# A change to a kernel

A Trainium2 kernel in raw Bass. Each change is traced through the code before it is run; then its result is given, and at the end why.

## The inputs

From the reference program:

~~~python
kernel_name = 'mk_perceiver_d2_seqx_r8_6a43cc'
~~~

The reference program's inputs, by name, type and shape:

~~~text
x: float32 [32, 64, 128]
ctx_1024: float32 [32, 1601, 128]
mask_Bx1xSxS2_if1: int32 [32, 1, 64, 1601]
L0_xattn_Wq: float32 [128, 128]
L0_xattn_Wk: float32 [128, 128]
L0_xattn_Wv: float32 [128, 128]
L0_xattn_gru_wih: float32 [384, 128]
L0_xattn_gru_whh: float32 [384, 128]
L0_xattn_gru_bih: float32 [384]
L0_xattn_gru_bhh: float32 [384]
L0_xattn_slot_norm_w: float32 [128]
L0_xattn_input_norm_w: float32 [128]
L0_attn_q_proj: float32 [128, 32]
L0_attn_k_proj: float32 [128, 32]
L0_ffn_gate_weight: float32 [8, 128]
L0_ffn_ln_gamma: float32 [128]
L0_ffn_ln_beta: float32 [128]
L0_ffn_wi: float32 [8, 128, 512]
L0_ffn_wo: float32 [8, 512, 128]
L0_ffn_conf_w1: float32 [64, 128]
L0_ffn_conf_b1: float32 [64]
L0_ffn_conf_w2: float32 [1, 64]
L0_ffn_conf_b2: float32 [1]
L0_ffn_comp_w: float32 [1, 128]
L0_ffn_comp_b: float32 [1]
L1_xattn_Wq: float32 [128, 128]
L1_xattn_Wk: float32 [128, 128]
L1_xattn_Wv: float32 [128, 128]
L1_xattn_Wo: float32 [128, 128]
L1_xattn_bo: float32 [128]
L1_attn_Wq: float32 [128, 128]
L1_attn_Wk: float32 [128, 128]
L1_attn_Wv: float32 [128, 256]
L1_attn_Wg: float32 [128, 256]
L1_attn_Wo: float32 [256, 128]
L1_attn_g_norm_w: float32 [32]
L1_ffn_gate_w: float32 [128, 8]
L1_ffn_ew1: float32 [8, 128, 256]
L1_ffn_ew2: float32 [8, 128, 256]
L1_ffn_ew3: float32 [8, 256, 128]
L1_ffn_sw1: float32 [128, 256]
L1_ffn_sw2: float32 [128, 256]
L1_ffn_sw3: float32 [256, 128]
~~~

## The kernel

This version passes the check below. Parts that the changes do not touch are left out, as marked.

~~~python
import concourse.bass as bass
from concourse import mybir
from contextlib import ExitStack
fp32 = mybir.dt.float32
bf16 = mybir.dt.bfloat16
i32 = mybir.dt.int32
ALU = mybir.AluOpType
ACT = mybir.ActivationFunctionType
AX = mybir.AxisListType
B, S, D, M = 32, 64, 128, 1601
T = B * S // 128
NC_ = -(-M // 128)
# ... lines 13 to 15 left out
class Chain:
    def __init__(self, eng, sem, per_turn=0, turn=None):
        self.eng, self.sem, self.n, self.per_turn, self.turn = eng, sem, 0, per_turn, turn
    def __call__(self, instruction):
        self.n += 1
        instruction.then_inc(self.sem, 1)
        at = self.n if self.turn is None else self.turn * self.per_turn + self.n
        self.eng.wait_ge(self.sem, at)
# ... lines 24 to 27 left out
class Memory:
# ... lines 29 to 31 left out
    def sb(self, name, shape, dt=fp32):
        return self.ctx.enter_context(self.nc.sbuf_tensor(f"{self.tag}_{name}", shape, dt))
    def ps(self, name, shape=(128, 512), dt=fp32):
        return self.ctx.enter_context(self.nc.psum_tensor(f"{self.tag}_{name}", list(shape), dt))
    def sem(self, name):
        self.sems.append(self.nc.alloc_semaphore(f"{self.tag}_{name}"))
        return self.sems[-1]
# ... lines 39 to 41 left out
class NormSems:
    def __init__(self, m):
        self.variance, self.rstd, self.shift = m.sem("ln_variance"), m.sem("ln_rstd"), m.sem("ln_shift")
        self.normed_dve, self.normed_act, self.transposed = m.sem("ln_normed_dve"), m.sem("ln_normed_act"), m.sem("ln_transposed")
        self.xnt_dve, self.xnt_act = m.sem("ln_xnt_dve"), m.sem("ln_xnt_act")
# ... lines 47 to 96 left out
def norm_block(nc, c, tag, fetch):
    with ExitStack() as ctx:
# ... lines 99 to 101 left out
        s, own = NormSems(m), m.sem("dve_own")
# ... lines 103 to 122 left out
def setup_stage(nc, c, p, keys):
    with ExitStack() as ctx:
# ... lines 125 to 130 left out
        loaded, x_loaded, zeroed, wk_scaled, folded = (m.sem(n) for n in ("loaded", "x_loaded", "zeroed", "wk_scaled", "folded"))
        own = m.sem("dve_own")
        loads = [(wq, p["L0_xattn_Wq"]), (wk, p["L0_xattn_Wk"]), (wv, p["L0_xattn_Wv"]), (wih, p["wihT"]),
                 (c.whhT, p["whhT"]), (bih, p["bih3"]), (bhh, p["bhh3"]), (ws, p["ws_col"]), (wp, p["wp_col"])]
        with nc.Block() as block:
            @block.sync
            def _(sp):
# ... lines 138 to 141 left out
                for l in range(4):
                    sp.wait_ge(keys.zeroed, l + 1)
# ... lines 144 to 148 left out
            def _(pool):
                nc.gpsimd.memset(c.ones[:, :], 1.0)
                nc.gpsimd.memset(c.half[:, :], -0.5)
                nc.gpsimd.memset(c.ident[:, :], 0.0).then_inc(zeroed, 1)
                pool.wait_ge(zeroed, 1)
                nc.gpsimd.affine_select(out=c.ident[:, :], in_=c.ident[:, :], compare_op=ALU.not_equal, fill=1.0,
                                        base=0, pattern=[[-1, 128]], channel_multiplier=1).then_inc(zeroed, 1)
                pool.wait_ge(zeroed, 2)
            @block.vector
            def _(dve):
# ... lines 159 to 167 left out
                nc.vector.tensor_scalar(c.mq[:, :], mq_ps[:, 0:128], ws[:, 0:1], float(D) ** -0.5, ALU.mult, ALU.mult)
# ... lines 169 to 174 left out
class SlotKeys:
    def __init__(self, nc, m, ctx_dram, ctxT_dram):
        self.nc, self.ctx_dram, self.ctxT_dram = nc, ctx_dram, ctxT_dram
        self.pn = [[m.sb(f"pn{l}{b}", [128, NC_, D + 1]) for b in range(2)] for l in range(4)]
        self.pT = [[m.sb(f"ctxT{l}{b}", [128, NC_ * 128]) for b in range(2)] for l in range(4)]
        self.rows_loaded = [[m.sem(f"ctx_loaded{l}{b}") for b in range(2)] for l in range(4)]
        self.turned_loaded = [m.sem(f"ctxT_loaded{l}") for l in range(4)]
        self.zeroed = m.sem("zeroed")
    def clear(self, dve):
        for l in range(4):
            for b in range(2):
                self.nc.vector.memset(self.pT[l][b][:, M:NC_ * 128], 0.0)
                last = self.nc.vector.memset(self.pn[l][b][:, FULL, 0:D], 0.0)
            last.then_inc(self.zeroed, 1)
# ... lines 189 to 191 left out
    def load_rows(self, sp, p, l):
        for b in range(2):
            rows = self.ctx_dram[2 * p + b, :, :]
            sp.dma_start(self.pn[l][b][:, 0:FULL, 0:D], rows[0:128 * FULL, :].rearrange("(c p) d -> p c d", p=128)).then_inc(self.rows_loaded[l][b], 16)
            sp.dma_start(self.pn[l][b][0:TAIL, FULL, 0:D], rows[128 * FULL:M, :]).then_inc(self.rows_loaded[l][b], 16)
def slot_attention_stage(nc, c, keys):
    R, L, NB = 3, 4, 2
# ... lines 199 to 201 left out
    with ExitStack() as ctx:
# ... lines 203 to 206 left out
        col = [[m.sb(f"col{l}{b}", [128, 3, NC_]) for b in range(NB)] for l in range(L)]
        sq = [m.sb(f"ctx_sq{b}", [128, NC_, D]) for b in range(NB)]
# ... lines 209 to 217 left out
        squared, meansq, rstd, normed, slots_in, out_turned, added = (m.sem(n) for n in (
            "ctx_squared", "ctx_meansq", "ctx_rstd", "ctx_norms", "slots_in", "out_turned", "x_added"))
        (sl_sq, q_nat, sl_meansq, sl_rstd, q_scaled, q_turned, q_ready, scored, centred, scaled, exped, slot_sum, weight, attn,
         summed, u_inv, u_scaled, u_turned, u_ready, gates, rz, n_in, n_out, slots) = (m.sem(n) for n in (
# ... lines 222 to 224 left out
        own = m.sem("dve_own")
# ... lines 226 to 240 left out
        with nc.Block() as block:
# ... lines 242 to 250 left out
            def _(pool):
                def norms(p, l, b):
# ... lines 253 to 255 left out
                    nc.gpsimd.tensor_tensor(pn[l][b][:, :, D:D + 1], ms[l][b][:, 1, :].unsqueeze(2), ms[l][b][:, 2, :].unsqueeze(2), ALU.mult).then_inc(normed, 1)
# ... lines 257 to 265 left out
                def weigh(s, b):
                    l = s % L
                    pool.wait_ge(slot_sum, NB * s + b + 1)
                    nc.gpsimd.tensor_tensor(col[l][b][:, 2, :], col[l][b][:, 1, :], ms[l][b][:, 2, :], ALU.mult).then_inc(weight, 1)
                    pool.wait_ge(weight, NB * s + b + 1)
                    nc.gpsimd.tensor_tensor(e[l][b][:, :, :], e[l][b][:, :, :], bc(col[l][b][:, 2, :], S), ALU.mult).then_inc(attn, 1)
# ... lines 272 to 285 left out
            def _(act):
                def prepare(p, l, b):
# ... lines 288 to 290 left out
                    nc.scalar.activation(sq[b][:, :, :], pn[l][b][:, :, 0:D], ACT.Square).then_inc(squared, 1)
# ... lines 292 to 303 left out
                def scale_update(t):
                    act.wait_ge(u_inv, t + 1)
                    nc.scalar.activation(un[:, :], U[t % 2][:, 0:D], ACT.Copy, scale=sc[t % L][:, 3:4]).then_inc(u_scaled, 1)
# ... lines 307 to 316 left out
                act.wait_ge(slots_in, 1)
# ... lines 318 to 323 left out
                for s in range(STEPS + 3):
# ... lines 325 to 335 left out
                    if ahead and round_of(s + 1) == 0:
                        act.wait_ge(slots_in, pair_of(s + 1) + 1)
# ... lines 338 to 350 left out
            def _(dve):
                def prepare(p, l, b, link):
                    dve.wait_ge(squared, turn_of[p, b])
                    link(nc.vector.tensor_reduce(out=ms[l][b][:, 0, :], in_=sq[b][:, :, :], op=ALU.add, axis=AX.X))
                    nc.vector.tensor_scalar(ms[l][b][:, 1, :], ms[l][b][:, 0, :], 1.0 / D, EPS, ALU.mult, ALU.add).then_inc(meansq, 1)
                def begin(s):
                    p = pair_of(s)
                    nc.vector.tensor_copy(slots_of(s)[:, :], c.XNT[:, 128 * p:128 * p + 128]).then_inc(slots_in, 1)
                def centre(s, b, link):
# ... lines 360 to 362 left out
                    link(nc.vector.tensor_reduce(out=col[l][b][:, 0, :], in_=view, op=ALU.max, axis=AX.X))
                    nc.vector.tensor_tensor(e[l][b][:, :, :], view, bc(col[l][b][:, 0, :], S), ALU.subtract).then_inc(centred, 1)
                def total(s, b, link):
                    l = s % L
                    dve.wait_ge(exped, NB * s + b + 1)
                    link(nc.vector.tensor_reduce(out=col[l][b][:, 0, :], in_=e[l][b][:, :, :], op=ALU.add, axis=AX.X))
                    nc.vector.reciprocal(col[l][b][:, 1, :], col[l][b][:, 0, :]).then_inc(slot_sum, 1)
                def finish(t):
                    p = pair_of(t)
                    dve.wait_ge(out_turned, p + 1)
                    nc.vector.tensor_tensor(c.X[:, p, :], G[:, 0:128], c.X[:, p, :], ALU.add).then_inc(added, 1)
                def query(s):
                    dve.wait_ge(q_nat, s + 1)
                    nc.vector.tensor_scalar(sc[s % L][:, 0:1], QB[:, 128:129], 1.0 / D, EPS, ALU.mult, ALU.add).then_inc(sl_meansq, 1)
                def invert(t, link):
                    g = t % L
                    dve.wait_ge(summed, t + 1)
                    link(nc.vector.tensor_scalar(sc[g][:, 2:3], U[t % 2][:, D:D + 1], EPS, None, ALU.add))
# ... lines 381 to 423 left out
            def _(pe):
# ... lines 425 to 436 left out
                def sums(s):
# ... lines 438 to 443 left out
                    for ch in range(NC_):
                        h = 128 if ch < FULL else TAIL
                        for b in range(NB):
                            last = nc.tensor.matmul(U[s % 2][S * b:S * b + S, 0:D + 1], e[l][b][0:h, ch, :],
# ... lines 448 to 452 left out
                def gate(t):
                    pe.wait_ge(u_ready, t + 1)
                    if t > 0:
                        pe.wait_ge(n_in, t)
                        if round_of(t - 1) == R - 1:
                            pe.wait_ge(added, pair_of(t - 1) + 1)
# ... lines 459 to 484 left out
                    if 0 <= t < STEPS:
                        turn_update(t)
                    if v >= 0 and round_of(v) == R - 1:
                        turn_out(v)
                    if 1 <= s <= STEPS:
                        sums(s - 1)
                    if ahead:
                        flip_query(s + 1)
                    if 0 <= t < STEPS:
                        gate(t)
def linear_attention_stage(nc, c, p):
    E = 32
    with ExitStack() as ctx:
        m = Memory(nc, ctx, "la")
        wq, wk = m.sb("wq", [128, E]), m.sb("wk", [128, E])
        qe, ke, kv = m.sb("q_expT", [E, T * 128]), m.sb("k_exp", [128, T, E]), m.sb("kv", [E, B, D + 1])
        z = m.sb("z", [128, 2, T])
        loaded, q_mm, q_exp, k_mm, k_exp, kv_mm, kv_out, num_mm, ones_set, done = (m.sem(n) for n in (
            "loaded", "q_projected", "q_exp", "k_projected", "k_exp", "kv_summed", "kv_copied", "numerators", "ones_set", "added"))
        own = m.sem("dve_own")
        def fetch(sp):
            sp.dma_start(wq[:, :], p["L0_attn_q_proj"]).then_inc(loaded, 16)
            sp.dma_start(wk[:, :], p["L0_attn_k_proj"]).then_inc(loaded, 16)
        norm_block(nc, c, "n1", fetch)
        bank = [m.ps(f"bank{q}") for q in range(8)]
        PER = 3
        SETS = [(t, min(PER, T - t)) for t in range(0, T, PER)]
        with nc.Block() as block:
            @block.tensor
            def _(pe):
                pe.wait_ge(loaded, 32)
                for t in range(T):
                    last = nc.tensor.matmul(bank[4][:, E * t:E * t + E], c.XNT[:, 128 * t:128 * t + 128], wk[:, :], start=True, stop=True)
                last.then_inc(k_mm, 1)
                for q in range(4):
                    nc.tensor.matmul(bank[q][0:E, :], wq[:, :], c.XNT[:, 512 * q:512 * q + 512], start=True, stop=True).then_inc(q_mm, 1)
                pe.wait_ge(k_exp, 1)
                for b in range(B):
                    q, h, o = 2 * (b // 8) + b % 2, 64 * (b % 2), 128 * (b // 2 % 4)
                    if q < 4 and b % 8 < 2:
                        pe.wait_ge(q_exp, q + 1)
                    last = nc.tensor.matmul(bank[q][0:E, o:o + 128], ke[h:h + 64, b // 2, :],
                                            c.XN[h:h + 64, b // 2, :], start=True, stop=True)
                    if b % 8 >= 6:
                        last.then_inc(kv_mm, 1)
                for n, (t0, k) in enumerate(SETS):
                    pe.wait_ge(kv_out, 9)
                    for t in range(t0, t0 + k):
                        for b in (2 * t, 2 * t + 1):
                            h, o = 64 * (b % 2), (D + 1) * (t - t0)
                            last = nc.tensor.matmul(bank[n][h:h + 64, o:o + D + 1], qe[:, 64 * b:64 * b + 64], kv[:, b, :], start=True, stop=True)
                    last.then_inc(num_mm, 1)
            @block.scalar
            def _(act):
                act.wait_ge(k_mm, 1)
                nc.scalar.activation(ke[:, :, :], bank[4][:, 0:T * E].rearrange("p (t e) -> p t e", e=E), ACT.Exp).then_inc(k_exp, 1)
                for q in range(4):
                    act.wait_ge(q_mm, q + 1)
                    nc.scalar.activation(qe[:, 512 * q:512 * q + 512], bank[q][0:E, :], ACT.Exp).then_inc(q_exp, 1)
            @block.vector
            def _(dve):
                link = Chain(dve, own)
                nc.vector.memset(kv[:, :, D:D + 1], 1.0).then_inc(kv_out, 1)
                for q in range(8):
                    dve.wait_ge(kv_mm, q + 1)
                    b0 = 8 * (q // 2) + q % 2
                    nc.vector.tensor_copy(kv[:, b0:b0 + 7:2, 0:D], bank[q][0:E, :].rearrange("p (b d) -> p b d", d=D)).then_inc(kv_out, 1)
                for n, (t0, k) in enumerate(SETS):
                    dve.wait_ge(num_mm, n + 1)
                    sums = bank[n][:, 0:k * (D + 1)].rearrange("p (t d) -> p t d", d=D + 1)[:, :, D]
                    link(nc.vector.tensor_scalar(z[:, 0, t0:t0 + k], sums, 1e-8, None, ALU.add))
                    link(nc.vector.reciprocal(z[:, 1, t0:t0 + k], z[:, 0, t0:t0 + k]))
                    for t in range(t0, t0 + k):
                        o = (D + 1) * (t - t0)
                        last = nc.vector.scalar_tensor_tensor(out=c.X[:, t, :], in0=bank[n][:, o:o + D], scalar=z[:, 1, t:t + 1],
                                                              in1=c.X[:, t, :], op0=ALU.mult, op1=ALU.add)
                last.then_inc(done, 1)
def capacity_moe_stage(nc, c, p):
    X8, I, CAP = 8, 512, 256
    J, SL = I // 128, CAP // 128
# ... lines 565 to 571 stand in the diff
        tokT = m.sb("tokT", [128, T * 128])
# ... lines 573 to 611 stand in the diff
                nc.gpsimd.iota(rev[:, :], pattern=[[-1, X8]], base=X8, channel_multiplier=0, allow_small_or_imprecise_dtypes=True)
                nc.gpsimd.iota(offs[:, :], pattern=[[CAP, X8]], base=0, channel_multiplier=0, allow_small_or_imprecise_dtypes=True).then_inc(const, 1)
# ... lines 614 to 631 stand in the diff
                dve.wait_ge(zeroed, 32)
                norm_dve(nc, dve, link, c.XN, TK, norm, s)
                dve.wait_ge(loaded, 32)
                for q in range(4):
                    dve.wait_ge(s.transposed, q + 1)
                    nc.vector.tensor_scalar(tokT[:, 512 * q:512 * q + 512], bank[q][:, :], ln[:, 0:1], ln[:, 1:2], ALU.mult, ALU.add).then_inc(s.xnt_dve, 1)
                dve.wait_ge(logit, 1)
                dve.wait_ge(const, 2)
                link(nc.vector.tensor_copy(lg[:, :, :], bank[4][:, 0:T * X8].rearrange("p (t e) -> p t e", e=X8)))
                link(nc.vector.tensor_reduce(out=col[:, 0, :], in_=lg[:, :, :], op=ALU.max, axis=AX.X))
                link(nc.vector.tensor_tensor(w1[:, :, :], lg[:, :, :], bc(col[:, 0, :], X8), ALU.subtract))
                nc.vector.tensor_scalar(w2[:, :, :], w1[:, :, :], 0.0, None, ALU.is_equal).then_inc(chose, 1)
                dve.wait_ge(chose, 1)
                rev_all = rev[:, :].unsqueeze(1).to_broadcast([128, T, X8])
                link(nc.vector.tensor_tensor(w2[:, :, :], w2[:, :, :], rev_all, ALU.mult))
                link(nc.vector.tensor_reduce(out=col[:, 1, :], in_=w2[:, :, :], op=ALU.max, axis=AX.X))
                nc.vector.tensor_tensor(oh[:, :, :], w2[:, :, :], bc(col[:, 1, :], X8), ALU.is_equal).then_inc(chose, 1)
                dve.wait_ge(expd, 1)
                link(nc.vector.tensor_reduce(out=col[:, 2, :], in_=w1[:, :, :], op=ALU.add, axis=AX.X))
                link(nc.vector.reciprocal(col[:, 3, :], col[:, 2, :]))
                dve.wait_ge(ranked, 1)
                src, dst = w1, w2
                link(nc.vector.memset(src[:, 0:1, :], 0.0))
                link(nc.vector.tensor_copy(src[:, 1:T, :], bank[5][:, 128:128 + (T - 1) * X8].rearrange("p (t e) -> p t e", e=X8)))
                k = 1
                while k < T:
                    nc.vector.tensor_copy(dst[:, 0:k, :], src[:, 0:k, :])
                    link(nc.vector.tensor_tensor(dst[:, k:T, :], src[:, k:T, :], src[:, 0:T - k, :], ALU.add))
                    src, dst, k = dst, src, 2 * k
                link(nc.vector.tensor_tensor(dst[:, :, :], bank[5][:, 0:128].rearrange("p (t e) -> p t e", e=X8), src[:, :, :], ALU.add))
                link(nc.vector.tensor_tensor(dst[:, :, :], dst[:, :, :], oh[:, :, :], ALU.mult))
                link(nc.vector.tensor_reduce(out=col[:, 4, :], in_=dst[:, :, :], op=ALU.add, axis=AX.X))
                link(nc.vector.tensor_scalar(col[:, 5, :], col[:, 4, :], float(CAP), None, ALU.is_lt))
                link(nc.vector.tensor_tensor(col[:, 3, :], col[:, 3, :], col[:, 5, :], ALU.mult))
                link(nc.vector.tensor_tensor(src[:, :, :], oh[:, :, :], offs[:, :].unsqueeze(1).to_broadcast([128, T, X8]), ALU.mult))
                link(nc.vector.tensor_reduce(out=col[:, 6, :], in_=src[:, :, :], op=ALU.add, axis=AX.X))
# ... lines 668 to 686 stand in the diff
            @block.scalar
            def _(act):
                act.wait_ge(zeroed, 32)
                norm_act(nc, act, c.XN, TK, norm, s)
                act.wait_ge(chose, 1)
                nc.scalar.activation(w1[:, :, :], w1[:, :, :], ACT.Exp).then_inc(expd, 1)
                for e in range(X8):
                    for j in range(J):
                        n = J * e + j
                        act.wait_ge(up, n + 1)
                        if e >= 2 and j == 0:
                            act.wait_ge(down, e - 1)
                        nc.scalar.activation(H[e % 2][:, j, :], bank[n % 4][:, 0:CAP], ACT.Gelu).then_inc(act_out, 1)
            @block.tensor
            def _(pe):
                transpose_pe(nc, pe, TK, bank, c.ident, s)
                pe.wait_ge(s.xnt_dve, 4)
                for t in range(T):
                    last = nc.tensor.matmul(bank[4][:, X8 * t:X8 * t + X8], tokT[:, 128 * t:128 * t + 128], gw[:, :], start=True, stop=True)
                last.then_inc(logit, 1)
                pe.wait_ge(chose, 2)
                oh2 = oh[:, :, :].rearrange("p t e -> p (t e)")
                nc.tensor.matmul(bank[5][:, 0:128], before[:, :], oh2, start=True, stop=True)
                nc.tensor.matmul(bank[5][:, 128:256], c.ones[:, :], oh2, start=True, stop=True).then_inc(ranked, 1)
                pe.wait_ge(back, 16)
                for q in range(4):
                    for j in range(4):
                        last = nc.tensor.transpose(bank[q][:, 128 * j:128 * j + 128], DS[:, 4 * q + j, :], c.ident[:, :])
                    last.then_inc(turned, 1)
                pe.wait_ge(w_loaded, 32)
                pe.wait_ge(dt_out, 4)
                for e in range(X8):
                    for j in range(J):
                        n = J * e + j
                        if n >= 4:
                            pe.wait_ge(act_out, n - 3)
                        nc.tensor.matmul(bank[n % 4][:, 0:CAP], wi[:, e, 128 * j:128 * j + 128], DT[:, CAP * e:CAP * e + CAP],
                                         start=True, stop=True).then_inc(up, 1)
                    pe.wait_ge(act_out, J * e + J)
                    if e >= 2:
                        pe.wait_ge(eo, e - 1)
                    for k in range(SL):
                        for j in range(J):
                            last = nc.tensor.matmul(bank[6 + e % 2][:, D * k:D * k + D], H[e % 2][:, j, 128 * k:128 * k + 128], wo[:, e, j, :],
                                                    start=(j == 0), stop=(j == J - 1))
                    last.then_inc(down, 1)
def masked_attention_stage(nc, c, p):
    H, DH, MASKED = 16, 8, -1e30
    NP, F = H // 2, 2 * DH
    PARTS_Q, PARTS_K = (0, 0, 1, 1, 0, 2), (0, 1, 0, 1, 2, 0)
    ROWS = F * len(PARTS_Q)
    PIECES = [(512 * w, min(512, M - 512 * w)) for w in range(4)]
    K_AT, V_AT = (0, 3, 6, 9), (7, 9, 11, 13)
    TURN_ROWS, FIRST = 3, 6
    WEIGH_AT = {FIRST + 5: (0, 1, 2, 3), FIRST + 9: (4, 5, 6, 7), FIRST + 14: (8, 9, 10, 11, 12)}
    SUMS_AT = FIRST + 14 - 16 + 1
    OUT1, OUT2 = 8, 12
    NE = 8
    STACKED = 16 * len(PARTS_K)
    with ExitStack() as ctx:
        m = Memory(nc, ctx, "ma")
        wq, wk, wv, wo, bo = (m.sb(n, [128, 128]) for n in ("wq", "wk", "wv", "wo", "bo"))
        QT = OT = c.XN[:, :, :].rearrange("p t d -> p (t d)")
        cT = [m.sb(f"ctxT{k}", [128, M]) for k in range(2)]
        KP, KR = m.sb("k_parts", [128, 3, M], bf16), m.sb("k_rest", [128, M])
        KF = [m.sb(f"k_stack{k}", [128, NP * M], bf16) for k in range(2)]
        KS = [flat[:, :].rearrange("p (n m) -> p n m", n=NP) for flat in KF]
        QR = m.sb("q_stack", [ROWS, NP, B * S], bf16)
        Q = [m.sb(f"q_blocks{k}", [128, NP, 2 * S], bf16) for k in range(2)]
        V = [m.sb(f"v{k}", [128, NC_, NP, F + 1]) for k in range(2)]
        mraw = m.sb("mask_raw", [128, M], i32)
        mb = [m.sb(f"mask_bias{k}", [128, M], bf16) for k in range(2)]
        masked = [m.sb(f"masked_scores{k}", [128, 512], bf16) for k in range(2)]
        ET = [m.sb(f"eT{k}", [128, 512]) for k in range(NE)]
        mx = m.sb("mx", [128, 4, 4])
        mw = m.sb("max_terms", [128, 4, 4])
        mp = mw[:, :, :].rearrange("p j t -> p (j t)").bitcast(bf16).rearrange("p (j t h) -> p j t h", j=4, h=2)[:, :, 1:4, 1]
        Osb, On, rden, acc = m.sb("sums_sb", [128, 256]), m.sb("out_norm", [128, 128]), m.sb("rden", [128, NP]), m.sb("acc", [128, S])
        blk2, blkq, eye2 = m.sb("blk2", [128, 2]), m.sb("blkq", [128, 2]), m.sb("eye2", [128, S])
        identb, eyes = m.sb("identb", [128, 128], bf16), m.sb("eyes", [128, 8, S], bf16)
        Qparts = KF[1][:, 0:3 * B * S].rearrange("p (t q) -> p t q", t=3)
        (w_loaded, const, q_mm, q_out, q_rest, q_split, q_stacked, mask_ready, q_ready, scored, maxed, max_ready, rows_mm, rows_ready,
         scored2, exped, weighed, o_read, o_turned, o_normed, o_back, o_done, projected, kh_out, k_out, split, v_out,
         out_mm, added, mask_loaded, bank_zero) = (m.sem(n) for n in (
            "w_loaded", "const", "q_projected", "q_scaled", "q_rest", "q_split", "q_stacked", "mask_ready", "q_ready", "scored", "maxed",
            "max_ready", "max_rows_mm", "max_rows", "scoredT", "exped", "weighed", "o_read", "o_turned", "o_normed",
            "o_back", "o_done", "projected", "kh_out", "k_out", "k_split", "v_out", "out_projected", "added", "mask_loaded", "bank_zero"))
        pool_own, ones_set = m.sem("pool_own"), m.sem("ones_set")
        ctx_loaded = [m.sem(f"ctx_loaded{k}") for k in range(2)]
        stacked = [m.sem(f"k_stacked{a}") for a in range(2)]
        own = m.sem("dve_own")
        UNITS = 2 * B
        def chunks_at(u, r):
            for back in (1, 2):
                ch = r + 16 * (back - 1) - FIRST
                if 0 <= u - back < UNITS and 0 <= ch < NC_:
                    yield u - back, ch
        def weighed_at(u, r):
            for back in (1, 2):
                if 0 <= u - back < UNITS:
                    for ch in WEIGH_AT.get(r + 16 * (back - 1), ()):
                        yield u - back, ch
# ... lines 789 to 791 left out
        def load_ctx(sp, b, k):
            sp.dma_start(cT[k][:, :], p["ctxT"][bass.ds(b, 1), :, :].rearrange("a d m -> (a d) m")).then_inc(ctx_loaded[k], 16)
        def load_mask(sp, b):
            rows = p["mask"][bass.ds(b, 1), :, :].rearrange("a s m -> (a s) m")
            for h in range(2):
                sp.dma_start(mraw[64 * h:64 * h + 64, :], rows).then_inc(mask_loaded, 16)
# ... lines 798 to 807 left out
        OB, PB, MB = m.ps("sums"), m.ps("proj"), m.ps("misc")
        with nc.Block() as block:
# ... lines 810 to 818 left out
            def _(pool):
# ... lines 820 to 822 left out
                nc.gpsimd.memset(eye2[:, :], 0.0).then_inc(const, 1)
# ... lines 824 to 826 left out
                for dst, k, step, base in fills:
                    pool.wait_ge(const, n)
                    nc.gpsimd.affine_select(out=dst[:, :], in_=dst[:, :], compare_op=ALU.not_equal, fill=1.0, base=-base,
                                            pattern=[[-step, k]], channel_multiplier=1).then_inc(const, 1)
                    n += 1
                half_rows = DH * len(PARTS_K)
                pool.wait_ge(const, n)
                nc.gpsimd.affine_select(out=blkq[:, :], in_=blkq[:, :], compare_op=ALU.is_gt, fill=0.0, base=1,
                                        pattern=[[-half_rows, 2]], channel_multiplier=1).then_inc(const, 1)
                pool.wait_ge(const, n + 1)
                nc.gpsimd.affine_select(out=blkq[:, :], in_=blkq[:, :], compare_op=ALU.is_gt, fill=0.0, base=half_rows,
                                        pattern=[[half_rows, 2]], channel_multiplier=-1).then_inc(const, 1)
                pool.wait_ge(const, n + 2)
                nc.gpsimd.tensor_copy(eyes[0:S, :, :], eye2[0:S, :].unsqueeze(1).to_broadcast([S, 8, S])).then_inc(const, 1)
                nc.gpsimd.tensor_copy(identb[:, :], c.ident[:, :]).then_inc(const, 1)
# ... lines 842 to 847 left out
            def _(act):
                for q in range(4):
                    act.wait_ge(q_mm, q + 1)
                    nc.scalar.activation(QT[:, 512 * q:512 * q + 512], (S1 + S2)[q][:, :], ACT.Copy, scale=float(DH) ** -0.5).then_inc(q_out, 1)
# ... lines 852 to 866 left out
        with nc.Block() as block:
# ... lines 868 to 891 left out
            def _(pool):
# ... lines 893 to 897 left out
                def prepare(b, k):
# ... lines 899 to 902 left out
                    q = QR[:, :, bass.ds(64 * b, S)].unsqueeze(2).to_broadcast([ROWS, NP, 2, S])
# ... lines 904 to 995 left out
            def _(dve):
# ... lines 997 to 1000 left out
                def slot(u, link):
# ... lines 1002 to 1004 left out
                    for r in range(16):
# ... lines 1006 to 1013 left out
                        if a == 1 and b >= 1 and r == OUT1:
                            dve.wait_ge(o_turned, b)
                            turned = MB[:, 0:256].rearrange("p (n f) -> p n f", f=32)
                            link(nc.vector.reciprocal(rden[:, :], turned[:, :, F]))
                            nc.vector.tensor_tensor(On[:, :].rearrange("p (n f) -> p n f", f=F), turned[:, :, 0:F], bc(rden[:, :], F), ALU.mult).then_inc(o_normed, 1)
# ... lines 1019 to 1023 left out
                    if u < UNITS:
                        dve.wait_ge(maxed, 16 * u + 16)
                        nc.vector.tensor_reduce(out=mw[:, :, 0], in_=mx[:, :, :], op=ALU.max, axis=AX.X)
                        link(nc.vector.tensor_reduce(out=mp[:, :, 0], in_=mx[:, :, :], op=ALU.max, axis=AX.X, negate=True))
                        with nc.allow_low_precision(reason="the three parts of the maximum are bf16, their sums fp32"):
                            link(nc.vector.tensor_reduce(out=mp[:, :, 1], in_=mw[:, :, 0:2], op=ALU.add, axis=AX.X, negate=True))
                            nc.vector.tensor_reduce(out=mp[:, :, 2], in_=mw[:, :, 0:3], op=ALU.add, axis=AX.X, negate=True).then_inc(max_ready, 1)
# ... lines 1031 to 1036 left out
            def _(act):
# ... lines 1038 to 1051 left out
                def rows(v):
# ... lines 1053 to 1065 left out
                def slot(u):
                    b, a = u // 2, u % 2
                    for r in range(16):
# ... lines 1069 to 1072 left out
                        if 1 <= u <= UNITS and r == TURN_ROWS:
                            rows(u - 1)
# ... lines 1075 to 1084 left out
        with nc.Block() as block:
# ... lines 1086 to 1092 left out
            def _(dve):
                nc.vector.tensor_tensor(c.X[:, :, :], c.X[:, :, :], bo[:, :].unsqueeze(1).to_broadcast([128, T, D]), ALU.add).then_inc(added, 1)
                dve.wait_ge(added, 1)
                for q in range(4):
                    dve.wait_ge(out_mm, q + 1)
                    nc.vector.tensor_tensor(c.X[:, 4 * q:4 * q + 4, :], (S1 + S2)[q][:, :].rearrange("p (t d) -> p t d", d=D), c.X[:, 4 * q:4 * q + 4, :], ALU.add).then_inc(added, 1)
def retention_stage(nc, c, p):
    NH, DQ, DV = 8, 16, 32
    HH, NG = 2, 4
    with ExitStack() as ctx:
# ... lines 1103 to 1113 left out
        (loaded, qk_mm, roped, blocked, vg_mm, v_out, g_act, g_out, s_mm, p_out, o_mm, o_sq, o_ms, o_rs, o_done, t_mm, t_act, y_mm, added, own, half_set) = (
            m.sem(n) for n in ("loaded", "qk_projected", "roped", "q_blocked", "vg_projected", "v_out", "gate_tanh", "gate_out", "scored", "decayed",
                               "o_summed", "o_squared", "o_meansq", "o_rstd", "o_done", "turned", "turned_out", "y_projected", "added", "dve_own", "half_set"))
# ... lines 1117 to 1199 left out
        with nc.Block() as block:
# ... lines 1201 to 1224 left out
            def _(dve):
# ... lines 1226 to 1228 left out
                for n in range(4):
                    part = slice(4 * NH * n, 4 * NH * n + 4 * NH)
                    dve.wait_ge(o_sq, 2 * n + 2)
                    link(nc.vector.tensor_reduce(out=ms[:, 0, part], in_=sq[:, 1024 * n:1024 * n + 1024].rearrange("p (h d) -> p h d", d=DV), op=ALU.add, axis=AX.X))
# ... lines 1233 to 1240 left out
        with nc.Block() as block:
# ... lines 1242 to 1263 left out
            def _(dve):
                for q in range(4):
                    dve.wait_ge(y_mm, q + 1)
                    xs = c.X[:, 4 * q:4 * q + 4, :]
                    nc.vector.tensor_tensor(xs, bank[4 + q][:, :].rearrange("p (t d) -> p t d", d=D), xs, ALU.add).then_inc(added, 1)
def top2_moe_stage(nc, c, p):
    X8, H = 8, 256
    J, Q = H // 128, 4
    N = X8 + 1
    with ExitStack() as ctx:
        m = Memory(nc, ctx, "tm")
        w1, w2, w3 = m.sb("w1", [128, N, H]), m.sb("w2", [128, N, H]), m.sb("w3", [128, N, J, D])
        gw = m.sb("gate", [128, X8])
        lg, a1, a2, o1, o2 = (m.sb(n, [128, T, X8]) for n in ("logits", "work1", "work2", "first", "second"))
        col, wt = m.sb("col", [128, 8, T]), m.sb("weights", [128, T, N])
        rev = m.sb("rev", [128, X8])
        SIL = [m.sb(f"silu{k}", [128, 512]) for k in range(3)]
        G = [m.sb(f"hidden{k}", [128, J, 512]) for k in range(3)]
        g_loaded, w_loaded, rev_set, logit, expd, shifted, weighed, up, silu, gated, down, added, own = (m.sem(n) for n in (
            "g_loaded", "w_loaded", "rev_set", "logits", "exp", "shifted", "weighed", "up", "silu", "gated", "down", "added", "dve_own"))
        def fetch(sp):
            sp.dma_start(gw[:, :], p["gate1"]).then_inc(g_loaded, 16)
            for e in range(N):
                src = [p[n][e] for n in ("ew1", "ew2", "ew3")] if e < X8 else [p[n] for n in ("sw1", "sw2", "sw3")]
# ... lines 1288 to 1292 left out
        with nc.Block() as block:
            @block.gpsimd
            def _(pool):
                nc.gpsimd.iota(rev[:, :], pattern=[[-1, X8]], base=X8, channel_multiplier=0, allow_small_or_imprecise_dtypes=True).then_inc(rev_set, 1)
            @block.tensor
            def _(pe):
                pe.wait_ge(g_loaded, 16)
                for t in range(T):
                    last = nc.tensor.matmul(bank[6][:, X8 * t:X8 * t + X8], c.XNT[:, 128 * t:128 * t + 128], gw[:, :], start=True, stop=True)
                last.then_inc(logit, 1)
                def rise(e, q):
                    for j in range(J):
# ... lines 1305 to 1309 left out
                        last.then_inc(up, 1)
                def fall(e, q):
                    n = e * Q + q
                    pe.wait_ge(gated, J * n + J)
                    if n >= 2:
                        pe.wait_ge(added, n - 1)
# ... lines 1316 to 1321 left out
                    last.then_inc(down, 1)
# ... lines 1323 to 1332 left out
            def _(act):
                act.wait_ge(shifted, 1)
                nc.scalar.activation(col[:, 3, :], col[:, 2, :], ACT.Exp).then_inc(expd, 1)
                for n in range(N * Q * J):
                    act.wait_ge(up, n + 1)
# ... lines 1338 to 1341 left out
            def _(dve):
                link = Chain(dve, own)
                rev_all = rev[:, :].unsqueeze(1).to_broadcast([128, T, X8])
                dve.wait_ge(logit, 1)
                link(nc.vector.tensor_copy(lg[:, :, :], bank[6][:, 0:T * X8].rearrange("p (t e) -> p t e", e=X8)))
                dve.wait_ge(rev_set, 1)
                def best(src, top, onehot):
                    link(nc.vector.tensor_reduce(out=col[:, top, :], in_=src, op=ALU.max, axis=AX.X))
                    link(nc.vector.tensor_tensor(a1[:, :, :], src, bc(col[:, top, :], X8), ALU.is_equal))
                    link(nc.vector.tensor_tensor(a1[:, :, :], a1[:, :, :], rev_all, ALU.mult))
                    link(nc.vector.tensor_reduce(out=col[:, 7, :], in_=a1[:, :, :], op=ALU.max, axis=AX.X))
                    link(nc.vector.tensor_tensor(onehot, a1[:, :, :], bc(col[:, 7, :], X8), ALU.is_equal))
# ... lines 1354 to 1357 left out
                nc.vector.tensor_tensor(col[:, 2, :], col[:, 1, :], col[:, 0, :], ALU.subtract).then_inc(shifted, 1)
                dve.wait_ge(expd, 1)
                link(nc.vector.tensor_scalar(col[:, 4, :], col[:, 3, :], 1.0, None, ALU.add))
                link(nc.vector.reciprocal(col[:, 5, :], col[:, 4, :]))
                link(nc.vector.tensor_tensor(col[:, 6, :], col[:, 5, :], col[:, 3, :], ALU.mult))
                nc.vector.tensor_tensor(o1[:, :, :], o1[:, :, :], bc(col[:, 5, :], X8), ALU.mult)
                link(nc.vector.tensor_tensor(o2[:, :, :], o2[:, :, :], bc(col[:, 6, :], X8), ALU.mult))
                nc.vector.tensor_tensor(wt[:, :, 0:X8], o1[:, :, :], o2[:, :, :], ALU.add)
                nc.vector.memset(wt[:, :, X8:N], 1.0).then_inc(weighed, 1)
# ... lines 1367 to 1372 left out
                def collect(e, q):
                    n = e * Q + q
                    dve.wait_ge(down, n + 1)
# ... lines 1376 to 1378 left out
                    last.then_inc(added, 1)
                    if n >= 1:
                        dve.wait_ge(added, n)
# ... lines 1382 to 1390 left out
def store_stage(nc, c, out):
    with ExitStack() as ctx:
        m = Memory(nc, ctx, "st")
        stored = m.sem("stored")
        with nc.Block() as block:
            @block.sync
            def _(sp):
                sp.dma_start(out.rearrange("b s d -> (b s) d").rearrange("(t p) d -> p t d", p=128), c.X[:, :, :]).then_inc(stored, 16)
                sp.wait_ge(stored, 16)
def perceiver(nc, p, out):
    with ExitStack() as ctx:
        m = Memory(nc, ctx, "c")
        c = Common()
        c.X, c.XN, c.XNT = m.sb("X", [128, T, D]), m.sb("XN", [128, T, D]), m.sb("XNT", [128, T * 128])
# ... lines 1405 to 1417 left out
def rotary_tables(np):
# ... lines 1419 to 1427 left out
    head = (row[:, None] // DQ % 2 == np.arange(2)[None, :]) * float(DQ) ** -0.5
# ... lines 1429 to 1431 left out
def by_feature(w):
    return w.T.reshape(D, 2, 4, D // 8).transpose(0, 1, 3, 2).reshape(D, D)
def kernel(**inputs):
# ... lines 1435 to 1460 left out
    for name, v in laid.items():
        v = np.ascontiguousarray(v)
        arrays["in_" + name] = v
        p[name] = nc.dram_tensor("in_" + name, v.shape, mybir.dt.from_np(v.dtype), kind="ExternalInput").ap()
    out = nc.dram_tensor("out", (B, S, D), fp32, kind="ExternalOutput").ap()
# ... lines 1466 to 1468 left out
~~~

## The check

Each version is built for the chip and then run in the instruction-level simulator with its race detector on. The run must end, and the outputs must be finite and agree with the reference within bounds. A version can fail by a data race, a semaphore race, a deadlock, NaN or inf, wrong values, a read of memory that it has not written, or a refusal by the build. The simulator fills memory that was never written with NaN and refuses most reads of bytes that still belong to an earlier tile.

## Change 1, to the kernel above

~~~diff
--- before.py
+++ after.py
@@ -565,7 +565,8 @@
     TRASH = X8 * CAP
     with ExitStack() as ctx:
         m = Memory(nc, ctx, "cm")
-        TK, DS, DT = m.sb("tokens", [128, T, D]), m.sb("dispatched", [128, T, D]), m.sb("dispatchedT", [128, T * 128])
+        TKI, DSI, DT = m.sb("tokens", [128, T, D + 1]), m.sb("dispatched", [128, T, D + 1]), m.sb("dispatchedT", [128, T * 128])
+        TK, DS = TKI[:, :, 0:D], DSI[:, :, 0:D]
         wi, wo = m.sb("wi", [128, X8, I]), m.sb("wo", [128, X8, J, D])
         H = [m.sb(f"hidden{k}", [128, J, CAP]) for k in range(2)]
         gw, ln = m.sb("gateT", [128, X8]), m.sb("ln", [128, 2])
@@ -573,39 +574,37 @@
         before, rev, offs = m.sb("before", [128, 128]), m.sb("rev", [128, X8]), m.sb("offs", [128, X8])
         lg, w1, w2, oh = (m.sb(n, [128, T, X8]) for n in ("logits", "work1", "work2", "onehot"))
         col = m.sb("col", [128, 8, T])
-        idx, gidx = m.sb("idx", [128, T], i32), m.sb("gather_idx", [128, T], i32)
-        zrow, trash = m.sb("zrow", [128, D]), m.sb("trash_row", [128, T])
+        idx, home = m.sb("idx", [128, T], i32), m.sb("home_idx", [128, T], i32)
+        trash = m.sb("trash_row", [128, T])
         norm = NormTiles(m)
-        slots_dram = nc.dram_tensor("slots_in", (TRASH + 128 * T, D), fp32, kind="Internal").ap()
-        eout_dram = nc.dram_tensor("slots_out", (TRASH + 128, D), fp32, kind="Internal").ap()
+        slots_dram = nc.dram_tensor("slots_in", (TRASH + 128 * T, D + 1), fp32, kind="Internal").ap()
+        home_dram = nc.dram_tensor("tokens_out", (128 * T + 128, D), fp32, kind="Internal").ap()
         s, own = NormSems(m), m.sem("dve_own")
         loaded, w_loaded, const, zero, zeroed, logit, expd, chose, ranked, routed = (m.sem(n) for n in (
             "loaded", "w_loaded", "const", "zero", "zeroed", "logits", "exp", "chosen", "ranks", "routed"))
-        sent, back, turned, dt_out, up, act_out, down, eo, eo_out, got, added, trashed, dve_up = (m.sem(n) for n in (
-            "sent", "back", "turned", "dispT", "up", "hidden", "down", "expert_rows", "stored", "gathered", "added", "trashed", "dve_up"))
+        sent, back, turned, dt_out, up, act_out, down, eo, returned, homed, added = (m.sem(n) for n in (
+            "sent", "back", "turned", "dispT", "up", "hidden", "down", "expert_rows", "returned", "homed", "added"))
+        got = [m.sem(f"got{n}") for n in range(4)]
         def fetch(sp):
             sp.dma_start(gw[:, :], p["gateT0"]).then_inc(loaded, 16)
             sp.dma_start(ln[:, :], p["ln_cols"]).then_inc(loaded, 16)
             sp.wait_ge(zero, 2)
-            sp.dma_start(slots_dram[0:TRASH, :].rearrange("(t p) d -> p t d", p=128), TK[:, :, :]).then_inc(zeroed, 16)
-            sp.dma_start(eout_dram[TRASH:TRASH + 128, :], zrow[:, :]).then_inc(zeroed, 16)
+            sp.dma_start(slots_dram[0:TRASH, :].rearrange("(t p) d -> p t d", p=128), TKI[:, :, :]).then_inc(zeroed, 16)
+            sp.dma_start(home_dram[0:128 * T, :].rearrange("(t p) d -> p t d", p=128), TK[:, :, :]).then_inc(zeroed, 16)
             sp.dma_start(wi[:, :, :], p["wi"].rearrange("e h i -> h e i")).then_inc(w_loaded, 16)
             sp.dma_start(wo[:, :, :, :], p["wo"].rearrange("e (j i) h -> i e j h", i=128)).then_inc(w_loaded, 16)
         nc.gpsimd.memset(TK[:, :, :], 0.0).then_inc(zero, 1)
-        nc.gpsimd.memset(zrow[:, :], 0.0).then_inc(zero, 1)
+        nc.gpsimd.iota(TKI[:, :, D], pattern=[[0, T]], base=128 * T, channel_multiplier=1, allow_small_or_imprecise_dtypes=True).then_inc(zero, 1)
         norm_block(nc, c, "n2", fetch)
         bank = [m.ps(f"bank{q}") for q in range(8)]
         with nc.Block() as block:
             @block.sync
             def _(sp):
                 sp.wait_ge(sent, 16 * T)
-                sp.dma_start(DS[:, :, :], slots_dram[0:TRASH, :].rearrange("(t p) d -> p t d", p=128)).then_inc(back, 16)
-                for e in range(X8):
-                    sp.wait_ge(eo, e + 1)
-                    rows = eout_dram[CAP * e:CAP * e + CAP, :].rearrange("(t p) d -> p t d", p=128)
-                    sp.dma_start(rows, DS[:, SL * e:SL * e + SL, :]).then_inc(eo_out, 16)
-                sp.wait_ge(eo_out, 16 * X8)
-                sp.wait_ge(zeroed, 32)
+                sp.dma_start(DSI[:, :, :], slots_dram[0:TRASH, :].rearrange("(t p) d -> p t d", p=128)).then_inc(back, 16)
+                sp.wait_ge(returned, 16 * T)
+                for n in range(4):
+                    sp.dma_start(TK[:, 4 * n:4 * n + 4, :], home_dram[512 * n:512 * n + 512, :].rearrange("(t p) d -> p t d", p=128)).then_inc(got[n], 16)
             @block.gpsimd
             def _(pool):
                 nc.gpsimd.iota(trash[:, :], pattern=[[128, T]], base=TRASH, channel_multiplier=1, allow_small_or_imprecise_dtypes=True)
@@ -614,18 +613,22 @@
                 nc.gpsimd.affine_select(out=before[:, :], in_=c.ones[:, :], compare_op=ALU.is_gt, fill=0.0,
                                         base=0, pattern=[[1, 128]], channel_multiplier=-1).then_inc(const, 1)
                 norm_pool(nc, pool, c.half, norm, s)
+                pool.wait_ge(zeroed, 32)
+                nc.gpsimd.iota(TKI[:, :, D], pattern=[[128, T]], base=0, channel_multiplier=1, allow_small_or_imprecise_dtypes=True).then_inc(const, 1)
+                pool.wait_ge(const, 3)
                 pool.wait_ge(routed, 1)
-                pool.wait_ge(zeroed, 32)
                 pool.wait_ge(s.normed_act, 4)
                 for t in range(T):
                     nc.gpsimd.indirect_dma_start(out=slots_dram, out_offset=bass.IndirectOffsetOnAxis(ap=idx[:, t:t + 1], axis=0),
-                                                 in_=TK[:, t, :], in_offset=None).then_inc(sent, 16)
-                pool.wait_ge(eo_out, 16 * X8)
+                                                 in_=TKI[:, t, :], in_offset=None).then_inc(sent, 16)
                 pool.wait_ge(sent, 16 * T)
-                for t in range(T):
-                    nc.gpsimd.indirect_dma_start(out=TK[:, t, :], out_offset=None, in_=eout_dram,
-                                                 in_offset=bass.IndirectOffsetOnAxis(ap=gidx[:, t:t + 1], axis=0)).then_inc(got, 16)
-                pool.wait_ge(got, 16 * T)
+                pool.wait_ge(homed, 1)
+                for e in range(X8):
+                    pool.wait_ge(eo, e + 1)
+                    for k in range(SL * e, SL * e + SL):
+                        nc.gpsimd.indirect_dma_start(out=home_dram, out_offset=bass.IndirectOffsetOnAxis(ap=home[:, k:k + 1], axis=0),
+                                                     in_=DS[:, k, :], in_offset=None).then_inc(returned, 16)
+                pool.wait_ge(returned, 16 * T)
             @block.vector
             def _(dve):
                 link = Chain(dve, own)
@@ -668,19 +671,18 @@
                 link(nc.vector.tensor_tensor(col[:, 6, :], col[:, 6, :], col[:, 4, :], ALU.add))
                 link(nc.vector.tensor_tensor(col[:, 0, :], col[:, 6, :], trash[:, :], ALU.subtract))
                 link(nc.vector.tensor_tensor(col[:, 0, :], col[:, 0, :], col[:, 5, :], ALU.mult))
-                nc.vector.tensor_tensor(idx[:, :], col[:, 0, :], trash[:, :], ALU.add)
-                link(nc.vector.tensor_scalar(col[:, 1, :], col[:, 6, :], -float(TRASH), None, ALU.add))
-                link(nc.vector.tensor_tensor(col[:, 1, :], col[:, 1, :], col[:, 5, :], ALU.mult))
-                nc.vector.tensor_scalar(gidx[:, :], col[:, 1, :], float(TRASH), None, ALU.add).then_inc(routed, 1)
+                nc.vector.tensor_tensor(idx[:, :], col[:, 0, :], trash[:, :], ALU.add).then_inc(routed, 1)
                 link(nc.vector.tensor_tensor(c.X[:, :, :], c.X[:, :, :], c.XN[:, :, :], ALU.add))
                 for q in range(4):
                     dve.wait_ge(turned, q + 1)
                     nc.vector.tensor_scalar(DT[:, 512 * q:512 * q + 512], bank[q][:, :], ln[:, 0:1], ln[:, 1:2], ALU.mult, ALU.add).then_inc(dt_out, 1)
+                nc.vector.tensor_copy(home[:, :], DSI[:, :, D]).then_inc(homed, 1)
                 for e in range(X8):
                     dve.wait_ge(down, e + 1)
                     nc.vector.tensor_copy(DS[:, SL * e:SL * e + SL, :], bank[6 + e % 2][:, 0:SL * D].rearrange("p (t d) -> p t d", d=D)).then_inc(eo, 1)
-                dve.wait_ge(got, 16 * T)
                 for t in range(T):
+                    if t % 4 == 0:
+                        dve.wait_ge(got[t // 4], 16)
                     last = nc.vector.scalar_tensor_tensor(out=c.X[:, t, :], in0=TK[:, t, :], scalar=col[:, 3, t:t + 1], in1=c.X[:, t, :],
                                                           op0=ALU.mult, op1=ALU.add)
                 last.then_inc(added, 1)
~~~

### Trace

**Step 1. The diff, hunk by hunk.**
- Hunk 1: `TK` and `DS` become views `[:, :, 0:D]` of `TKI` and `DSI`, `[128, 16, 129]` fp32.
- Hunk 2: `gidx` and `zrow` go and `home` (i32 `[128, 16]`) comes. `slots_dram` rows grow to 129 elements. `eout_dram` is replaced by `home_dram`, 2048 + 128 rows of 128. Semaphores `eo_out`, single `got`, `trashed`, `dve_up` go; `returned`, `homed` and four `got[n]` come. Column D of `TKI` is preset. The sync queue reads `home_dram` back in four DMAs.
- Hunk 3: Pool rewrites column D after `zeroed`, sends 129-wide rows, then scatters `DS` rows into `home_dram` by `home`.
- Hunk 4: the `gidx` arithmetic goes, `routed` moves to the `idx` write, DVE makes `home` and waits `got[t // 4]`.

**Step 2. Space and names.** Each of `TKI` and `DSI` is 16·129·4 = 8256 bytes per partition against 8192. That is +128 together, +64 for `home`, −64 for `gidx`, −512 for `zrow`. SBUF use falls. The listed semaphores go from 13 to 15. The printed lines leave no user of `gidx`, `zrow`, `eout_dram` or `eo_out`.

**Step 3. Is every preset byte written before it is read?** `memset(TK)` and `iota(TKI[:, :, D], pattern=[[0, T]], base=128 * T, channel_multiplier=1)` each add 1 to `zero`, and the sync queue waits `zero` at 2. The two write disjoint columns that together cover `TKI`. The DMA then fills slot rows 0..2047 with zeros and a last element of 2048 + p, the same for each t. Home rows 0..2047 get zeros. Rows 2048..2175 of `home_dram` are never filled, but the readback covers only `512 * n` to `512 * n + 512`, ending at 2047. No unwritten read arises.

**Step 4. Can the second iota overwrite column D too early or too late?** Pool has `wait_ge(zeroed, 32)` in front of it, so both preset DMAs have landed. `wait_ge(const, 3)` follows, before the scatters read `TKI[:, t, :]`. The values are 128·t + p: token 0 at t = 0, p = 0, and 2047 at t = 15, p = 127, all exact in fp32. DVE waits `const` at 2, which is met by Pool's first two increments; the third is later in Pool's program, behind `norm_pool` and the `zeroed` wait. The norm writers touch only columns 0..127 and still wait `zeroed` at 32. The bodies of `norm_dve`, `norm_act` and `transpose_pe` are left out, so how they index the strided `TK` view cannot be checked.

**Step 5. The outward scatter.** `idx` is expert base plus rank for kept tokens, and `trash[p, t]` = 2048 + 128·t + p for dropped ones. Every row is unique over all 16 DMAs, so they can overlap freely. `sent` reaches 256 before the sync queue loads `DSI`. `back` then gates the PE transposes, as before.

**Step 6. Is `home` made from landed data, and legally?** DVE has waited `turned` up to 4, and PE increments it only after `wait_ge(back, 16)`. The copy `tensor_copy(home[:, :], DSI[:, :, D])` converts fp32 to i32 on SBUF operands. The later DVE writes go to `DS`, columns 0..127, and do not touch column 128. `homed` orders the copy before Pool's DMAs. Within one DMA, `home[:, k]` holds distinct tokens or 2048 + p, which differs by partition, so the indices are unique there.

**Step 7. Are the destinations unique between the sixteen returning DMAs?** The loop reads:

`pool.wait_ge(eo, e + 1)`
`nc.gpsimd.indirect_dma_start(out=home_dram, ... ap=home[:, k:k + 1] ...).then_inc(returned, 16)`

For e = 0 it issues k = 0 and k = 1 back to back; for e = 3, k = 6 and 7; for e = 7, k = 14 and 15. The only wait on `returned` in Pool is `16 * T`, after the loop. The `eo` wait orders a DMA after DVE's copy, not after the preceding DMA's write.

An empty slot at partition p keeps 2048 + p whatever its k. There are 2048 slots and 2048 tokens, eight experts at 256 each. Unless routing is exactly balanced, some expert is short. Suppose expert 2 has 240 tokens: its slots 240..255 lie in k = 5, partitions 112..127, with homes 2160..2175. If expert 5 has 250, its empty slots lie in k = 11, partitions 122..127, with homes 2170..2175. DMAs k = 5 and k = 11 then both write rows 2170..2175. Any two short experts share at least row 2175, at partition 127. One expert with fewer than 128 tokens suffices by itself: k = 2e and k = 2e + 1 then share rows.

**Step 8. Does anything order those writes?** The Trainium skill's DMA page says two DMAs through the same engine are not ordered in their writes, and that the author's ordering is the completion semaphore. No such wait stands between them. That these rows are never read removes wrong values, not the pair of unordered writes. Whether the detector resolves indirect rows is not printed; nevertheless the sixteen scatters of step 5 pass to one tensor with disjoint rows, which is consistent with tracking actual rows.

**Step 9. Readback and deadlock.** The sync queue waits `returned` at 256, so all home writes precede the four loads. Old readers of `TK` are finished: the scatters through `sent`, and PE's transposes before the expert work that `eo` follows. `got[n]` each has one DMA and is waited at 16, at t = 0, 4, 8 and 12. `TK[p, t]` receives home row 128·t + p, the right token. PE's wait for `eo` at e − 1 needs only DVE copies, which do not wait on Pool, so there is no cycle.

**Step 10. Values.** Dropped tokens read zero home rows, and their weight `col[:, 3, :]` is masked anyway. Empty slots feed finite expert rows that end in rows never read back.

**Step 11. Weighing.** Shapes, counts and the arithmetic all hold. The standing fault is the shared rows 2048..2175, written by several DMAs without a `returned` wait between them. It arises for nearly any routing, as only two short experts are needed. The forecast is a data race on `home_dram`. The remaining chance of a pass rests on a detector that takes same-queue scatters as ordered.

Verdict before the run: it fails with a data race (chance of passing: 33 in 100).

### Result

The version failed with a data race.

~~~text
RaceCondition: Single-core race (core 0)
WRITE(tokens_out) without proper synchronization with prior op WRITE(tokens_out) that updates cm_returned to 16, but this WRITE only waited on cm_returned >= 0 since its last clear or decrement (96 increments before that are not counted). Both are SDMA packets (numbered per (queue, engine) ring, over the whole run, in the order their producers registered them): prior is packet #16 on SWDGE queue 0 (qPoolDynamic) engine 4; current is packet #17 on SWDGE queue 0 (qPoolDynamic) engine 4: same ring (engine 4), but no packet from #16 up to (not including) #17 carries DMB or WB, and a bit on the lat [cut]
Prior Instruction I-8255 :  PL DMACopy out=[dt.float32@tokens_out_set:[[128, 2176], [1, 128]]] in=[dt.float32@cm_dispatched_set:[[2064, 128], [1, 128]], dt.int32@cm_home_idx_set:[[16, 128], [1, 1]], R[Pool_last_index_8253]] queue=qPoolDynamic mode=Copy oob_is_err=True cce_op=AluOpType.bypass single_packet=False ant_dge_precooked=False  update:S[cm_returned]+=16
Current Instruction I-8258 :  PL DMACopy out=[dt.float32@tokens_out_set:[[128, 2176], [1, 128]]] in=[dt.float32@cm_dispatched_set+129:[[2064, 128], [1, 128]], dt.int32@cm_home_idx_set+1:[[16, 128], [1, 1]], R[Pool_last_index_8256]] queue=qPoolDynamic mode=Copy oob_is_err=True cce_op=AluOpType.bypass single_packet=False ant_dge_precooked=False  update:S[cm_returned]+=16
~~~

## Trying a fix

Step 7 found it: I-8255 and I-8258 are the returning DMAs k = 0 and k = 1 (`home` offsets 0 and 1), unordered on `tokens_out` packets #16 and #17. The preset's `[[0, T]]` repeats homes; each slot needs its own row. The message is cut.

~~~diff
--- before.py
+++ after.py
@@ -579,5 +579,5 @@
         norm = NormTiles(m)
         slots_dram = nc.dram_tensor("slots_in", (TRASH + 128 * T, D + 1), fp32, kind="Internal").ap()
-        home_dram = nc.dram_tensor("tokens_out", (128 * T + 128, D), fp32, kind="Internal").ap()
+        home_dram = nc.dram_tensor("tokens_out", (2 * 128 * T, D), fp32, kind="Internal").ap()
         s, own = NormSems(m), m.sem("dve_own")
         loaded, w_loaded, const, zero, zeroed, logit, expd, chose, ranked, routed = (m.sem(n) for n in (
@@ -595,5 +595,5 @@
             sp.dma_start(wo[:, :, :, :], p["wo"].rearrange("e (j i) h -> i e j h", i=128)).then_inc(w_loaded, 16)
         nc.gpsimd.memset(TK[:, :, :], 0.0).then_inc(zero, 1)
-        nc.gpsimd.iota(TKI[:, :, D], pattern=[[0, T]], base=128 * T, channel_multiplier=1, allow_small_or_imprecise_dtypes=True).then_inc(zero, 1)
+        nc.gpsimd.iota(TKI[:, :, D], pattern=[[128, T]], base=128 * T, channel_multiplier=1, allow_small_or_imprecise_dtypes=True).then_inc(zero, 1)
         norm_block(nc, c, "n2", fetch)
         bank = [m.ps(f"bank{q}") for q in range(8)]
~~~

Empty slot 128·t + p now carries home 2048 + 128·t + p, so all sixteen DMAs write distinct rows, as the outward scatters do. The largest index, 4095, is exact in fp32 and inside the 4096 rows; readback still ends at 2047. SBUF and semaphore counts stay. The remaining risk is a fault hidden behind this one: the strided `TK` view, the third `const` increment or the final loads into `TK`. Chance of passing: 88 in 100.

The patched version passed the check.

The run confirms that distinct filler homes remove the race and that no fault the check sees lay behind it; it was not run on a chip. The patch cures the fault: the sixteen returning scatters may still be in flight together, with no wait added, and now write distinct rows. It gives up DRAM only, since `home_dram` grows from 2176 rows to 4096. The risks listed in the forecast did not show.

## Why change 1 failed

The deciding rule is in the message and in the Trainium skill's DMA page: one ring does not order two writes; a wait on the first DMA's completion semaphore does. Before the change each expert's rows went to their own slice of `eout_dram`, the gathers filled separate `TK[:, t, :]`, and the shared filler row, once preset, was only read.

On a chip the order is equally open, but the readback stops at row 2047, so by the code only unread rows are affected: the checker objects, the output is unharmed (not run).

The trace in hindsight. Step 7 decided it, with step 8 supplying the missing order. The reported pair is step 7's last case, k = 2e and 2e + 1 with e = 0, not the two-expert example. An empty slot in k = 0 means fewer than 128 tokens in expert 0; no rows are printed, but if actual rows are compared, as the patched run supports, the reported pair implies that count.

The first result settles the doubt in step 11: the detector does not take the writes of two scatters on one queue as ordered. The patched version, which passes with the same waits and distinct rows, supports the inference in step 8 that actual rows are compared. Step 4 left the strided use of `TK` in `norm_dve`, `norm_act` and `transpose_pe` open as unprinted; the patched version keeps that view and passes.

To carry over. When a change scatters rows by computed indices over several DMAs with no completion wait between them, check that all the destination indices, the fillers for empty slots included, are unique across those DMAs and not only within one, even where the rows are never read.
